# A change to a kernel

A Trainium2 kernel in Tile for eight cores. Each change is traced through the code before it is run; then its result is given, and at the end why.

## The inputs

From the reference program:

~~~python
kernel_name = 'mk_flamingo_gated_d2_seqx_r4_679b9d'
~~~

The reference program's inputs, by name, type and shape, before any split over the cores:

~~~text
x: bfloat16 [4, 1024, 256]
ctx_768: bfloat16 [4, 77, 192]
g_xattn: bfloat16 [2]
g_ffn: bfloat16 [2]
L0_xattn_Wq: bfloat16 [256, 256]
L0_xattn_bq: bfloat16 [256]
L0_xattn_Wk: bfloat16 [192, 256]
L0_xattn_bk: bfloat16 [256]
L0_xattn_Wv: bfloat16 [192, 256]
L0_xattn_bv: bfloat16 [256]
L0_xattn_Wo: bfloat16 [256, 256]
L0_xattn_bo: bfloat16 [256]
L0_ffn_Wg: bfloat16 [256, 8]
L0_ffn_W1: bfloat16 [8, 256, 1024]
L0_ffn_b1: bfloat16 [8, 1024]
L0_ffn_W2: bfloat16 [8, 1024, 256]
L0_ffn_b2: bfloat16 [8, 256]
L1_xattn_w_q: bfloat16 [256, 1024]
L1_xattn_w_kv: bfloat16 [192, 2048]
L1_xattn_w_out: bfloat16 [1024, 256]
L1_xattn_b_out: bfloat16 [256]
L1_ffn_W_in: bfloat16 [256, 1024]
L1_ffn_b_in: bfloat16 [1024]
L1_ffn_W_out: bfloat16 [1024, 256]
L1_ffn_b_out: bfloat16 [256]
~~~

## The kernel

This version passes the check below. Parts that the changes do not touch are left out, as marked.

~~~python
import contextlib
import concourse.bass as bass
import concourse.tile as tile
from concourse import mybir
from concourse.libnrt import get_dma_mask_from_physical, logical_to_physical_core_id
from concourse.kernels.custom_comms.mesh import tile_mesh_allgather_device
BF = mybir.dt.bfloat16
F32 = mybir.dt.float32
F16 = mybir.dt.float16
I32 = mybir.dt.int32
I16 = mybir.dt.int16
I8 = mybir.dt.int8
U32 = mybir.dt.uint32
ACT = mybir.ActivationFunctionType
ALU = mybir.AluOpType
AX = mybir.AxisListType
ET = mybir.EngineType
GROUPS = [list(range(8))]
KV = 77
SAFE = 128
def input_shard_spec():
    return {
        "x": (("core_a", "core_b"), "hbm", None),
        "ctx_768": (("core_a", "core_b"), None, None),
    }
def kernel(tc, ins, outs):
    nc = tc.nc
    out = outs[0]
    with (
        tc.sbuf_pool(name="const", bufs=1) as cp,
        tc.sbuf_pool(name="work", bufs=1) as wp,
        tc.sbuf_pool(name="rot", bufs=2) as rp,
        tc.psum_pool(name="psA", bufs=2) as pa,
        tc.psum_pool(name="psB", bufs=3) as pb,
        tc.psum_pool(name="psC", bufs=1) as pc,
    ):
        _body(tc, nc, ins, out, cp, wp, rp, pa, pb, pc)
def _body(tc, nc, ins, out, cp, wp, rp, pa, pb, pc):
    ins = {k: v[:] for k, v in ins.items()}
    V, S, G, T = nc.vector, nc.scalar, nc.gpsimd, nc.tensor
    def psA(dtype=F32, shape=None, name="psA"):
        return pa.tile(shape or [128, 2, 512], dtype, name=name, tag="A")
    def psB(dtype=F32, shape=None, name="psB"):
        return pb.tile(shape or [128, 512], dtype, name=name, tag="B")
    def psC(dtype=F32, shape=None, name="psC"):
        return pc.tile(shape or [128, 512], dtype, name=name, tag="C")
    def bg(n=4000):
        return tc.high_priority(offset=-n)
    def ct(shape, dtype, name):
        return cp.tile(shape, dtype, name=name)
    x_sb = ct([128, 4, 256], BF, "x_sb")
    nc.sync.dma_start(out=x_sb[:], in_=ins["x"][0].rearrange("(p c) d -> p c d", c=4))
    ctx_sb = ct([KV, 192], BF, "ctx_sb")
    nc.scalar.dma_start(out=ctx_sb[:], in_=ins["ctx_768"][0])
    def wload(name, k, n, eng=nc.sync, nm=None, cols=None, tag=None):
        src = ins[name]
        p = src.shape[0] // k
        t = cp.tile([p, k, n], BF, name=nm or name, tag=tag or nm or name)
        s = src if cols is None else src[:, cols[0]:cols[1]]
        eng.dma_start(out=t[:], in_=s.rearrange("(k p) n -> p k n", p=p))
        return t
    Wk0 = wload("L0_xattn_Wk", 2, 256, nc.scalar)
    Wq0 = wload("L0_xattn_Wq", 2, 256)
    bst0 = ct([8, 128], BF, "bst0")
    nc.scalar.dma_start(out=bst0[0:2, :], in_=ins["L0_xattn_bq"].rearrange("(m p) -> m p", p=128))
# ... lines 66 to 73 left out
    Wg = wload("L0_ffn_Wg", 2, 8)
    bb = ct([128, 3, 256], BF, "bb")
    for i, nm in enumerate(("L0_xattn_bo", "L1_xattn_b_out", "L1_ffn_b_out")):
        nc.sync.dma_start(out=bb[:, i, :], in_=ins[nm].unsqueeze(0).to_broadcast([128, 256]))
    Wq1 = wload("L1_xattn_w_q", 2, 1024)
    Wkv1 = wload("L1_xattn_w_kv", 2, 2048)
# ... lines 80 to 86 left out
    def load_experts(es):
        for e in es:
            if e % 2 == 0:
                load_experts.grp = cp.tile([128, 4, 2048], BF, name=f"mw{e}", tag=f"mw{e // 2}")
            grp = load_experts.grp
            w1 = grp[:, (e % 2) * 2, :].rearrange("p (k f) -> p k f", k=2)
            nc.sync.dma_start(out=w1, in_=ins["L0_ffn_W1"][e].rearrange("(k p) f -> p k f", p=128))
            w2 = grp[:, (e % 2) * 2 + 1, :].rearrange("p (k f) -> p k f", k=8)
            nc.sync.dma_start(out=w2, in_=ins["L0_ffn_W2"][e].rearrange("(k p) f -> p k f", p=128))
            W1.append(w1)
            W2.append(w2)
    load_experts(range(8))
    Wo1 = wload("L1_xattn_w_out", 8, 256, tag="L1_xattn_w_q")
    S.preload_act_table_set("natural_log_exp_and_others")
    ident = ct([128, 128], BF, "ident")
    G.memset(ident[:], 0.0)
    G.affine_select(out=ident[:], in_=ident[:], compare_op=ALU.not_equal, fill=1.0, base=0,
                    pattern=[[-1, 128]], channel_multiplier=1)
    ident16 = ct([128, 128], F16, "ident16")
# ... lines 106 to 128 left out
    MV = ct([128, 10, 16], BF, "MV")
# ... lines 130 to 134 left out
    U = ct([128, 128], BF, "U")
# ... lines 136 to 138 left out
    iota8 = ct([128, 8], F32, "iota8")
    G.iota(iota8[:], pattern=[[1, 8]], base=0, channel_multiplier=0, allow_small_or_imprecise_dtypes=True)
    iotas = ct([128, 256], F16, "iotas")
    G.iota(iotas[:], pattern=[[1, 256]], base=0, channel_multiplier=0, allow_small_or_imprecise_dtypes=True)
    identf = ct([128, 128], F32, "identf")
    G.tensor_copy(out=identf[:], in_=ident[:])
    zer = ct([128, 512], BF, "zer")
    V.memset(zer[:], 0.0)
    psw = psC()
    for i in range(9):
        T.matmul(psw[:], lhsT=zer[:, 0:128], rhs=zer[:], start=True, stop=True)
    def ln_tiles(nm):
        return (wp.tile([128, 4, 6], F32, name=nm + "st"), wp.tile([128, 4, 2], F32, name=nm + "mv"),
                wp.tile([128, 4], F32, name=nm + "rs"), wp.tile([128, 4], F32, name=nm + "nm"))
    def ln_stats(src, tiles, c):
        st, mv = tiles[0:2]
        V.bn_stats(out=st[:, c, :], in_=src[:, c, :])
        V.bn_aggr(out=mv[:, c, :], in_=st[:, c, :])
    ln_last = [None]
    def ln_rs(tiles, lo, hi):
        st, mv, rs, nm = tiles
        S.activation(rs[:, lo:hi], mv[:, lo:hi, 1], ACT.Ln, bias=eps[:])
        ln_last[0] = S.activation(rs[:, lo:hi], rs[:, lo:hi], ACT.Exp, scale=-0.5)
        V.scalar_tensor_tensor(out=nm[:, lo:hi], in0=mv[:, lo:hi, 0], scalar=-1.0, in1=rs[:, lo:hi],
                               op0=ALU.mult, op1=ALU.mult)
    def ln_apply(src, dst, tiles, c, eng):
        st, mv, rs, nm = tiles
        if eng == "v":
            return V.tensor_scalar(out=dst[:, c, :], in0=src[:, c, :], scalar1=mv[:, c, 0:1], scalar2=rs[:, c:c + 1],
                            op0=ALU.subtract, op1=ALU.mult)
        else:
            S.activation(dst[:, c, :], src[:, c, :], ACT.Identity, bias=nm[:, c:c + 1], scale=rs[:, c:c + 1])
    def groups(ns):
        out = []
        for i, n in enumerate(ns):
            if out and out[-1][2] == n:
                out[-1] = (out[-1][0], i + 1, n)
            else:
                out.append((i, i + 1, n))
        return out
    def cpy(eng, out, in_):
        if eng == "s":
            return S.copy(out=out, in_=in_)
        return V.tensor_copy(out=out, in_=in_)
    def transpose_half(dst, src, h, eng, bias=None, after=None):
        f16 = src.dtype == F16
        ps = psB(F16 if f16 else BF, [128, 2, 512])
        for c in range(2):
            for k in range(2):
                t = T.transpose(ps[:, k, c * 128:(c + 1) * 128], src[:, 2 * h + c, k * 128:(k + 1) * 128],
                            ident16[:] if f16 else ident[:])
        if bias is None:
            with tc.issue_after(after.ins) if after else contextlib.nullcontext():
                return t, cpy(eng, dst[:, :, h * 256:(h + 1) * 256], ps[:, :, 0:256])
        else:
# ... lines 194 to 196 left out
    def regs(engines, src, mn, mxv):
        why = "sums of at most 512 tokens of this core"
        _, vals = nc.values_load_multi_w_load_instructions(
            src, engines=engines, min_val=mn, max_val=mxv, skip_runtime_bounds_check_because=why)
        return vals
    def warm(n, t):
        ps = psC()
        for i in range(n):
            with tc.issue_after(t.ins):
                t = T.matmul(ps[:], lhsT=zer[:, 0:128], rhs=zer[:], start=True, stop=True)
        return t
    def flag(rec, nm, n=64):
        ok = wp.tile([128, n], BF, name=nm + "ok")
        r2 = rec.rearrange("p c h -> p (c h)")
        V.tensor_scalar(out=ok[:], in0=r2, scalar1=1e-30, scalar2=None, op0=ALU.is_ge)
        V.scalar_tensor_tensor(out=ok[:], in0=r2, scalar=1e25, in1=ok[:], op0=ALU.is_le, op1=ALU.mult)
        ps = psB()
        T.matmul(ps[0:1, 0:n], lhsT=ones[:, 0:1], rhs=ok[:], start=True, stop=True)
        fl = wp.tile([1, 1], I32, name=nm + "fl")
        V.tensor_reduce(out=fl[:], in_=ps[0:1, 0:n], axis=AX.X, op=ALU.min)
        return fl
    def unsafe(fl):
        return regs([ET.PE, ET.Activation, ET.DVE], fl[0:1, 0:1], 0, 128)[0] < SAFE
    def softmax_rows(sf, halves):
        n = 16 // halves
        m = wp.tile([128, 16], F32, name="gmax")
        for i in range(halves):
            o = i * 1280 // halves
            sv = sf[:, o:o + n * KV].rearrange("p (h c) -> p h c", c=KV)
            mv = m[:, i * n:(i + 1) * n]
            V.tensor_reduce(out=mv, in_=sv, axis=AX.X, op=ALU.max)
            V.tensor_tensor(out=sv, in0=sv, in1=mv.unsqueeze(2).to_broadcast([128, n, KV]), op=ALU.subtract)
            V.memset(sf[:, o + n * KV:o + 1280 // halves], 0.0)
        pb_ = wp.tile([128, 1280], BF, name="gp", tag="b8a")
        S.activation(pb_[:], sf[:], ACT.Exp)
        return pb_
    ctxT = ct([96, 2, KV], BF, "ctxT")
    psx = psB(BF, [128, 1024])
    for k in range(2):
        T.transpose(psx[0:96, k * 128:k * 128 + KV], ctx_sb[:, k * 96:(k + 1) * 96], ident[0:KV, 0:KV])
    S.copy(out=ctxT[:], in_=psx[0:96, 0:256].rearrange("p (k c) -> p k c", k=2)[:, :, 0:KV])
    V.tensor_copy(out=cpad[:, :, 256:256 + KV], in_=psx[0:96, 0:256].rearrange("p (k c) -> p k c", k=2)[:, :, 0:KV])
    psb = psB(BF, [128, 1024])
    T.transpose(psb[:, 0:8], bst0[:], ident[0:8, 0:8])
    bT0 = ct([128, 8], F32, "bT0")
    V.tensor_copy(out=bT0[:], in_=psb[:, 0:8])
    bqT, bkT, bvT = bT0[:, 0:2], bT0[:, 2:4], bT0[:, 6:8]
    ln0 = ln_tiles("ln0")
    xn0 = wp.tile([128, 4, 256], F16, name="xn0", tag="u1")
    xT0 = wp.tile([128, 2, 512], F16, name="xT0", tag="u2")
# ... lines 247 to 253 left out
    for m in range(2):
        ps = psB()
        for k in range(2):
            T.matmul(ps[:, 0:KV], lhsT=Wk0[:, k, m * 128:(m + 1) * 128], rhs=ctxT[:, k, :], start=k == 0, stop=k == 1)
        kT = rp.tile([128, KV], F16, name="kT0")
        V.tensor_scalar(out=kT[:], in0=ps[:, 0:KV], scalar1=bkT[:, m:m + 1], scalar2=None, op0=ALU.add)
        kb_last = G.tensor_tensor(out=kbd0[:, m, 0:616].rearrange("p (i c) -> p i c", c=KV),
                        in0=kT[:].unsqueeze(1).to_broadcast([128, 8, KV]),
                        in1=M0[:].unsqueeze(2).to_broadcast([128, 8, KV]), op=ALU.mult)
    qT0 = wp.tile([128, 2, 512], F16, name="qT0", tag="u3")
    for m in range(2):
        ps = psB()
        for k in range(2):
            T.matmul(ps[:], lhsT=Wq0[:, k, m * 128:(m + 1) * 128], rhs=xT0[:, k, :], start=k == 0, stop=k == 1)
        V.tensor_scalar(out=qT0[:, m, 0:256], in0=ps[:, 0:256], scalar1=bqT[:, m:m + 1], scalar2=None, op0=ALU.add)
        S.activation(qT0[:, m, 256:512], ps[:, 256:512], ACT.Identity, bias=bqT[:, m:m + 1])
    PT0 = wp.tile([128, 10, 512], BF, name="PT0", tag="pt")
    sc_mm = []
    for jj in range(5):
        ps = psA()
        for a in range(2):
            j = jj * 2 + a
            m, r = divmod(j, 5)
            sc0 = T.matmul(ps[:, a, :], lhsT=kbd0[:, m, r * 128:(r + 1) * 128], rhs=qT0[:, m, :], start=True, stop=True)
        sc_mm.append(sc0)
        S.activation(PT0[:, jj * 2:jj * 2 + 2, :], ps[:], ACT.Exp)
    hr0 = [(128 * j // KV, min(7, (128 * j + 127) // KV)) for j in range(5)]
    Vbd0 = ct([128, 10, 3, 17], F16, "Vbd0")
    for j in range(5):
# ... lines 283 to 285 left out
    for m in range(2):
        ps = psB()
        for j in range(5):
            h0, h1 = hr0[j]
            for h in range(h0, h1 + 1):
                o = 256 + 128 * j - KV * h
                for k in range(2):
                    with tc.issue_after(sc_mm[0].ins):
                        T.matmul(ps[:, j * 48 + (h - h0) * 16:j * 48 + (h - h0) * 16 + 16], lhsT=cpad[:, k, o:o + 128],
                                 rhs=Wv0[:, k, m * 128 + h * 16:m * 128 + h * 16 + 16], start=k == 0, stop=k == 1)
        pv = ps[:, 0:240].rearrange("p (j i d) -> p j i d", j=5, i=3)
        for lo, hi, n in groups([h1 - h0 + 1 for h0, h1 in hr0]):
            cpy("v", Vbd0[:, m * 5 + lo:m * 5 + hi, 0:n, 0:16], pv[:, lo:hi, 0:n, :])
    tg = ct([128, 4], F32, "tg")
    psg = psC()
    T.matmul(psg[:, 0:4], lhsT=ones[0:1, :], rhs=gr[:], start=True, stop=True)
    S.activation(tg[:], psg[:, 0:4], ACT.Exp, scale=2.0)
    V.tensor_scalar(out=tg[:], in0=tg[:], scalar1=1.0, scalar2=None, op0=ALU.add)
    V.reciprocal(tg[:], tg[:])
    V.tensor_scalar(out=tg[:], in0=tg[:], scalar1=-2.0, scalar2=1.0, op0=ALU.mult, op1=ALU.add)
    xTr = wp.tile([128, 2, 512], BF, name="xTr", tag="u5")
    for k in range(2):
        ps = psC(BF, [128, 1024])
        for c in range(4):
            T.transpose(ps[:, c * 128:(c + 1) * 128], x_sb[:, c, k * 128:(k + 1) * 128], ident[:])
        cpy("v", xTr[:, k, :], ps[:, 0:512])
    ps = psC()
    for k in range(2):
        T.matmul(ps[:, 0:8], lhsT=ones[:], rhs=Wg[:, k, :], start=k == 0, stop=k == 1)
    wgf = ct([128, 2, 8], F32, "wgf")
    wgs = ct([128, 2, 2, 8], BF, "wgs")
    V.scalar_tensor_tensor(out=wgf[:], in0=ps[:, 0:8].unsqueeze(1).to_broadcast([128, 2, 8]), scalar=-1.0 / 256.0,
                           in1=Wg[:], op0=ALU.mult, op1=ALU.add)
    V.tensor_copy(out=wgs[:, :, 0, :], in_=wgf[:])
    V.tensor_tensor(out=wgs[:, :, 1, :], in0=wgf[:], in1=wgs[:, :, 0, :], op=ALU.subtract)
    boB = ct([128, 2, 128], BF, "boB")
    V.tensor_copy(out=boB[:], in_=bT0[:, 4:6].unsqueeze(2).to_broadcast([128, 2, 128]))
    woT = ct([128, 2, 256], BF, "woT")
    ps = psC(BF, [128, 1024])
    for k in range(2):
        for m in range(2):
            T.transpose(ps[:, k * 256 + m * 128:k * 256 + (m + 1) * 128], Wo0[:, m, k * 128:(k + 1) * 128], ident[:])
    cpy("v", woT[:], ps[:, 0:512].rearrange("p (k n) -> p k n", k=2))
    ps = psC()
# ... lines 330 to 337 left out
    V.tensor_scalar(out=wwf[:], in0=ps[:, 0:16].rearrange("p (m e) -> p m e", m=2), scalar1=tg[:, 0:1], scalar2=None,
                    op0=ALU.mult)
    V.tensor_copy(out=wws[:, :, 0, :], in_=wwf[:])
    V.tensor_tensor(out=wws[:, :, 1, :], in0=wwf[:], in1=wws[:, :, 0, :], op=ALU.subtract)
    blog = ct([128, 8], F32, "blog")
    V.tensor_scalar(out=blog[:], in0=ps[:, 16:24], scalar1=tg[:, 0:1], scalar2=None, op0=ALU.mult)
# ... lines 344 to 350 left out
    on0 = wp.tile([128, 4, 256], F16, name="on0", tag="u4")
    oT0 = wp.tile([128, 2, 512], F16, name="oT0", tag="u6")
    x1 = wp.tile([128, 4, 256], F32, name="x1", tag="f1")
    wos0 = wp.tile([128, 2, 256], F16, name="wos0")
    with tc.issue_after(kb_last.ins):
        G.tensor_scalar(out=wos0[:], in0=Wo0[:], scalar1=tg[:, 0:1], scalar2=None, op0=ALU.mult)
    xh1 = wp.tile([128, 4, 256], BF, name="xh1")
    ln1 = ln_tiles("ln1")
    xTs = wp.tile([128, 2, 1280], BF, name="xTs")
    G.memset(xTs[:, :, 1024:1280], 0.0)
    rec0 = wp.tile([128, 4, 16], F32, name="rec0")
    def pv0(c):
        ps = psB()
# ... lines 364 to 372 left out
        V.tensor_tensor(out=on0[:, c, :].rearrange("p (h d) -> p h d", d=16), in0=pv[:, :, 0:16],
                        in1=rec.unsqueeze(2).to_broadcast([128, 16, 16]), op=ALU.mult)
# ... lines 375 to 384 left out
    wqT = cp.tile([128, 8, 256], BF, name="wqT", tag="wqT")
    for hf in range(2):
        ps = psB(BF, [128, 4, 256])
# ... lines 388 to 390 left out
        V.tensor_copy(out=wqT[:, hf * 4:(hf + 1) * 4, :], in_=ps[:])
    kT1 = wp.tile([128, 8, KV], BF, name="kT1")
    for hf in range(2):
        ps = psB(F32, [128, 4, 128])
# ... lines 395 to 398 left out
        V.tensor_copy(out=kT1[:, hf * 4:(hf + 1) * 4, :], in_=ps[:, :, 0:KV])
    QK = ct([128, 2, 1280], BF, "QK")
# ... lines 401 to 411 left out
    lg = wp.tile([128, 4, 8], F32, name="lg")
    mx = wp.tile([128, 4, 8], F32, name="mx")
    ix = wp.tile([128, 4, 8], U32, name="ix")
    ixf = wp.tile([128, 4, 2], F32, name="ixf")
    oh = wp.tile([128, 2, 4, 2, 8], BF, name="oh")
    sel = wp.tile([128, 2, 4, 8], BF, name="sel")
    sp = wp.tile([128, 4, 2, 8], F32, name="sp")
    sl = wp.tile([128, 4, 2], F32, name="sl")
    tots = wp.tile([128, 2, 4, 8], F32, name="tots")
    w_last, x_last = [None], [None]
    def wo0(c):
        ps = x1p[:, c, :]
        for k in range(2):
            t = T.matmul(ps, lhsT=oT0[:, k, c * 128:(c + 1) * 128], rhs=wos0[:, k, :], start=False, stop=k == 1,
                         skip_group_check=True)
        return t
    fl0 = []
    gt = wp.tile([128, 4, 2], F32, name="gt")
    oif = wp.tile([128, 8, 8], F32, name="oif")
    V.memset(oif[:, :, 4], 0.0)
    oi = wp.tile([128, 72], I32, name="oi")
    cntf = wp.tile([128, 8], F32, name="cntf")
    Pm = wp.tile([128, 4, 256], BF, name="Pm", tag="u1")
    A0 = wp.tile([128, 4, 2, 256], BF, name="A0")
    def attend(flagged):
        for c in range(4):
            pv0(c)
            if flagged and c == 3:
                fl0.append(flag(rec0[:], "f0"))
            if c % 2:
                transpose_half(oT0, on0, c // 2, None, bvT)
    attend(True)
    with tc.If(unsafe(fl0[0])):
        for c in range(4):
            sf = wp.tile([128, 1280], F32, name="gs", tag="b8c")
            for m in range(2):
                for a in range(2):
                    ps = psB()
                    T.matmul(ps[:, 0:308], lhsT=qT0[:, m, c * 128:(c + 1) * 128], rhs=kbd0[:, m, a * 308:(a + 1) * 308],
                             start=True, stop=True)
                    V.tensor_scalar(out=sf[:, m * 640 + a * 308:m * 640 + (a + 1) * 308], in0=ps[:, 0:308],
                                    scalar1=1e4, scalar2=-1e4, op0=ALU.min, op1=ALU.max)
            pb_ = softmax_rows(sf, 2)
            for m in range(2):
                ps = psB(BF, [128, 1024])
                for j in range(5):
                    T.transpose(ps[:, j * 128:(j + 1) * 128], pb_[:, (m * 5 + j) * 128:(m * 5 + j + 1) * 128], ident[:])
                V.tensor_copy(out=PT0[:, m * 5:m * 5 + 5, c * 128:(c + 1) * 128],
                              in_=ps[:, 0:640].rearrange("p (j t) -> p j t", j=5))
        attend(False)
    Vbd1 = ct([128, 10, 3, 64], BF, "Vbd1")
    hr = []
    for j in range(10):
        hr.append((128 * j // KV, min(15, (128 * j + 127) // KV)))
    def values1(j0, n, eng, after=None):
        ps = psA(F32, [128, 4, 256]) if n == 4 else psB(F32, [128, 2, 256])
        for j in range(j0, j0 + n):
            h0, h1 = hr[j]
            for h in range(h0, h1 + 1):
                o = 256 + 128 * j - KV * h
                for k in range(2):
                    with tc.issue_after(w_last[0].ins):
                        t = T.matmul(ps[:, j - j0, (h - h0) * 64:(h - h0 + 1) * 64], lhsT=cpad[:, k, o:o + 128],
                                     rhs=Wkv1[:, k, 1024 + h * 64:1024 + (h + 1) * 64], start=k == 0, stop=k == 1)
        w_last[0] = t
        def store(after):
            for lo, hi, m in groups([hr[j][1] - hr[j][0] + 1 for j in range(j0, j0 + n)]):
                with tc.issue_after(after.ins) if after else contextlib.nullcontext():
                    cpy(eng, Vbd1[:, j0 + lo:j0 + hi, 0:m, :], ps[:, lo:hi, 0:m * 64].rearrange("p j (i d) -> p j i d", d=64))
        return store
    def route():
        for c in range(4):
            for k in range(2):
                for i in range(2):
                    T.matmul(psl[:, c * 8:c * 8 + 8], lhsT=oT0[:, k, c * 128:(c + 1) * 128], rhs=wws[:, k, i, :],
                             start=False, stop=c + k + i == 5, skip_group_check=True)
        for c in range(4):
            w_last[0] = wo0(c)
        values1(0, 4, "s")(None)
        V.tensor_tensor(out=lg[:], in0=psl[:, 0:32].rearrange("p (c e) -> p c e", e=8),
                        in1=blog[:].unsqueeze(1).to_broadcast([128, 4, 8]), op=ALU.add)
# ... lines 493 to 496 left out
        V.tensor_copy(out=ixf[:], in_=ix[:, :, 0:2])
# ... lines 498 to 500 left out
        sl_ = V.tensor_tensor(out=sel[:], in0=oh[:, :, :, 0, :], in1=oh[:, :, :, 1, :], op=ALU.add)
        psp = psB()
        T.matmul(psp[:, 0:32], lhsT=U[:], rhs=sel[:, 0].rearrange("p c e -> p (c e)"), start=True, stop=False)
        T.matmul(psp[:, 0:32], lhsT=ones[:], rhs=sel[:, 1].rearrange("p c e -> p (c e)"), start=False, stop=True)
        w_last[0] = T.matmul(psp[:, 32:96], lhsT=ones[:], rhs=sel[:].rearrange("p i c e -> p (i c e)"), start=True, stop=True)
        for c in range(4):
            with tc.issue_after(sl_.ins):
                ln_stats(x1p, ln1, c)
            if c % 2:
                ln_rs(ln1, c - 1, c + 1)
        V.tensor_tensor(out=sp[:], in0=oh[:, 0], in1=psp[:, 0:32].rearrange("p (c e) -> p c e", e=8).unsqueeze(2)
                        .to_broadcast([128, 4, 2, 8]), op=ALU.mult)
        V.tensor_reduce(out=sl[:], in_=sp[:], axis=AX.X, op=ALU.add)
        S.copy(out=tots[:], in_=psp[:, 32:96].rearrange("p (i c e) -> p i c e", i=2, c=4))
        values1(4, 2, "s")(ln_last[0])
        w_last[0] = warm(4, w_last[0])
        for c in range(4):
            for i in range(2):
                V.tensor_scalar(out=A0[:, c, i, :], in0=iotas[:], scalar1=sl[:, c, i:i + 1], scalar2=None, op0=ALU.is_equal)
            x_last[0] = S.activation(xh1[:, c, :], x1p[:, c, :], ACT.Identity, bias=ln1[3][:, c:c + 1], scale=ln1[2][:, c:c + 1])
        V.tensor_tensor(out=gt[:], in0=mx[:, :, 0:2], in1=ln1[2][:].unsqueeze(2).to_broadcast([128, 4, 2]), op=ALU.mult)
        S.activation(gt[:], gt[:], ACT.Exp, scale=-1.0)
        G.tensor_copy(out=oif[:, :, 0:4], in_=tots[:, 1].rearrange("p c e -> p e c"))
# ... lines 524 to 528 left out
        for c in range(4):
            G.tensor_tensor(out=Pm[:, c, :], in0=A0[:, c, 0, :], in1=A0[:, c, 1, :], op=ALU.add)
    psb = psC(BF, [128, 1024])
    T.transpose(psb[:, 0:88], bst[:], ident[0:88, 0:88])
    bT = ct([128, 88], F32, "bT")
    V.tensor_copy(out=bT[:], in_=psb[:, 0:88])
    route()
    gcp = []
    for c in range(4):
        ps = psB(F32, [128, 2, 256]) if c < 3 else psC(F32, [128, 2, 256])
        for d in range(2):
            for i in range(2):
                with tc.issue_after(w_last[0].ins):
                    g_mm = T.matmul(ps[:, d, :], lhsT=xh1[:, c, d * 128:(d + 1) * 128], rhs=A0[:, c, i, :], start=i == 0,
                                    stop=i == 1)
        gcp.append(cpy("vsvs"[c], xTs[:, :, c * 256:(c + 1) * 256], ps[:]))
    w_last[0] = g_mm
    v1out = values1(6, 4, "v")
    with tc.issue_after(gcp[3].ins):
        tld = S.preload_act_table_set("gelu_apprx_tanh_and_others")
    cnt_pe = regs([ET.PE], oi[0:1, 64:72], 1, 512)
    cnt_act = regs([ET.Activation], oi[0:1, 64:72], 1, 512)
    cnt_v = regs([ET.DVE], oi[0:1, 64:72], 1, 512)
    yTs = wp.tile([128, 2, 1664], BF, name="yTs", tag="pt")
    yTe = [wp.tile([128, 2, 512 + 128], BF, name=f"yTe{i}", tag=f"y{i}") for i in range(2)]
    xes = [cp.tile([128, 2, 512 + 128], BF, name=f"xe{i}", tag=("kbd0", "Vbd0", "xe2")[i]) for i in range(3)]
    for t in yTe:
        G.memset(t[:], 0.0)
    gs = wp.tile([128, 8], F32, name="gs8")
    last_xcp0 = [None]
    def gates():
        with tc.issue_after(last_xcp0[0].ins):
            V.tensor_scalar(out=gt[:], in0=gt[:], scalar1=1.0, scalar2=None, op0=ALU.add)
        V.reciprocal(gt[:], gt[:])
        gb = wp.tile([128, 4, 2], BF, name="gb")
        V.tensor_copy(out=gb[:], in_=gt[:])
        ps = psC()
        for c in range(4):
            for j in range(2):
                for i in range(2):
                    T.matmul(ps[:, c * 2 + j:c * 2 + j + 1], lhsT=A0[:, c, i, j * 128:(j + 1) * 128], rhs=gb[:, c, i:i + 1],
                             start=i == 0, stop=i == 1)
        V.tensor_scalar(out=gs[:], in0=ps[:, 0:8], scalar1=tg[:, 2:3], scalar2=None, op0=ALU.mult)
    hTs = {}
    cm_last = [None]
    y_last, pe_last = [None], [None]
    def begin(e):
# ... lines 576 to 583 left out
        if e == 0:
            last_xcp0[0] = xcp
            v1out(xcp)
            for h in range(2):
                with tc.issue_after(xcp.ins):
                    cpy("v", x1[:, 2 * h:2 * h + 2, :], x1p[:, 2 * h:2 * h + 2, :])
        hT = wp.tile([128, 8, 512], BF, name="hTe", tag="b8c" if e % 2 == 0 else "b8a")
        return dict(e=e, sp=sp_, sa=sa_, sv=sv_, xe=xe, hT=hT)
    def ffn1(st, f):
        e = st["e"]
        ps = psB()
        for k in range(2):
            pe_last[0] = T.matmul(ps[:].shape_from_register(st["sp"]), lhsT=W1[e][:, k, f * 128:(f + 1) * 128],
                     rhs=st["xe"][:, k, 0:512].shape_from_register(st["sp"]), start=k == 0, stop=k == 1)
        return S.activation(st["hT"][:, f, :].shape_from_register(st["sa"]), ps[:].shape_from_register(st["sa"]),
                            ACT.Gelu_apprx_tanh, bias=b1T[:, e * 8 + f:e * 8 + f + 1])
    def ffn2(st, f):
        e = st["e"]
        if f == 0:
            st["ps"] = psA()
        for d in range(2):
            cm_last[0] = T.matmul(st["ps"][:, d, :].shape_from_register(st["sp"]), lhsT=W2[e][:, f, d * 128:(d + 1) * 128],
                     rhs=st["hT"][:, f, :].shape_from_register(st["sp"]), start=f == 0, stop=f == 7)
    def finish(st):
        e, ps = st["e"], st["ps"]
        off = regs([ET.DVE], oi[0:1, e * 8:e * 8 + 8], 0, 384)
        ye = yTe[e % 2]
        for d in range(2):
            V.tensor_scalar(out=ye[:, d, 0:512].shape_from_register(st["sv"]),
                            in0=ps[:, d, :].shape_from_register(st["sv"]),
                            scalar1=b2T[:, e * 2 + d:e * 2 + d + 1], scalar2=None, op0=ALU.add)
        for c in range(4):
            y_last[0] = V.tensor_copy(out=yTs[:, :, bass.ds(off[c] + c * 384, 128)], in_=ye[:, :, bass.ds(off[4 + c], 128)])
    b1T, b2T, binT = bT[:, 0:64], bT[:, 64:80], bT[:, 80:88]
    def scale_tiles(nm):
        return ct([128, 8], F32, nm + "sc"), ct([128, 8], F32, nm + "iv")
    def scales(sc, iv):
        V.tensor_scalar(out=iv, in0=iv, scalar1=1e-8, scalar2=None, op0=ALU.max)
        V.reciprocal(sc, iv)
        V.tensor_scalar(out=sc, in0=sc, scalar1=127.0, scalar2=None, op0=ALU.mult)
        V.tensor_scalar(out=iv, in0=iv, scalar1=1.0 / 127.0, scalar2=None, op0=ALU.mult)
    wos, woi = scale_tiles("wo")
    wis, wii = scale_tiles("wi")
    wiq8 = ct([128, 8, 256], I8, "wiq8")
    wi_ps = [None]
    def wi_part(i):
        hf = i // 2
        if i % 2 == 0:
            ps = wi_ps[0] = psC(BF, [128, 4, 256])
            for f in range(4):
                for k in range(2):
                    T.transpose(ps[:, f, k * 128:(k + 1) * 128], Win[:, k, (hf * 4 + f) * 128:(hf * 4 + f + 1) * 128], ident[:])
            for f in range(4):
                V.tensor_reduce(out=wii[:, hf * 4 + f:hf * 4 + f + 1], in_=ps[:, f, :], axis=AX.X, op=ALU.max,
                                apply_absolute_value=True)
            scales(wis[:, hf * 4:hf * 4 + 4], wii[:, hf * 4:hf * 4 + 4])
        else:
            ps = wi_ps[0]
            for f in range(4):
                V.tensor_scalar(out=wiq8[:, hf * 4 + f, :], in0=ps[:, f, :], scalar1=wis[:, hf * 4 + f:hf * 4 + f + 1],
                                scalar2=None, op0=ALU.mult)
    def wo_part(hf):
        fs = slice(hf * 4, (hf + 1) * 4)
        for f in range(hf * 4, hf * 4 + 4):
            with tc.issue_after(y_last[0].ins):
                V.tensor_reduce(out=woi[:, f:f + 1], in_=Wout[:, f, :], axis=AX.X, op=ALU.max, apply_absolute_value=True)
        scales(wos[:, fs], woi[:, fs])
    wiq = cp.tile([128, 8, 256], BF, name="wiq", tag="wqT")
# ... lines 652 to 654 left out
    PgT = wp.tile([128, 4, 2, 128], BF, name="PgT", tag="u3")
    def aside(e):
        if e in (0, 1, 3, 4):
            wi_part((0, 1, 0, 2, 3)[e])
        if e in (6, 7):
            c0 = (e - 6) * 2
            ps = psC(BF, [128, 4, 256])
            for c in (c0, c0 + 1):
                for j in range(2):
                    T.transpose(ps[:, c - c0, j * 128:(j + 1) * 128], Pm[:, c, j * 128:(j + 1) * 128], ident[:])
            for c in (c0, c0 + 1):
                for j in range(2):
                    V.tensor_scalar(out=PgT[:, c, j, :], in0=ps[:, c - c0, j * 128:(j + 1) * 128],
                                    scalar1=gs[:, c * 2 + j:c * 2 + j + 1], scalar2=None, op0=ALU.mult)
        if e == 7:
            with tc.issue_after(last_xcp[0].ins):
                for c in range(4):
                    G.tensor_copy(out=x1h[:, c, :], in_=x1[:, c, :])
                    g = G.tensor_tensor(out=x1l[:, c, :], in0=x1[:, c, :], in1=x1h[:, c, :], op=ALU.subtract)
            g_last[0] = g
            with tc.issue_after(g.ins):
                for hf in range(2):
                    g_last[0] = G.tensor_copy(out=wiq[:, hf * 4:(hf + 1) * 4, :], in_=wiq8[:, hf * 4:(hf + 1) * 4, :])
    x1h = wp.tile([128, 4, 256], BF, name="x1h", tag="u5")
    x1l = wp.tile([128, 4, 256], BF, name="x1l", tag="u6")
# ... lines 680 to 692 left out
        aside(e)
        prev = cur
    x2 = x1
    xn2 = wp.tile([128, 4, 256], BF, name="xn2", tag="u1")
    xT2 = wp.tile([128, 2, 512], BF, name="xT2", tag="u2")
    ln2 = ln_tiles("ln2")
    oT1 = cp.tile([128, 4, 8, 128], BF, name="oT1", tag="mw1")
    on1 = cp.tile([128, 4, 1024], BF, name="on1", tag="mw3")
    x3 = wp.tile([128, 4, 256], F32, name="x3", tag="xTs")
    rec1 = wp.tile([128, 4, 16], F32, name="rec1")
    xn3 = wp.tile([128, 4, 256], BF, name="xn3", tag="u4")
    xT3 = wp.tile([128, 2, 512], BF, name="xT3", tag="u6")
    ln3 = ln_tiles("ln3")
    am4 = wp.tile([128, 4], F32, name="am4")
    with tc.issue_after(last_gelu.ins):
        S.preload_act_table_set("natural_log_exp_and_others")
    def combine(c):
        ps = psB(BF, [128, 2, 512])
        for j in range(2):
            for d in range(2):
                T.transpose(ps[:, j, d * 128:(d + 1) * 128],
                            yTs[:, d, c * 384 + j * 128:c * 384 + (j + 1) * 128], ident[:])
        ys = rp.tile([128, 2, 256], BF, name="ys")
        cpy("svsv"[c], ys[:], ps[:, :, 0:256])
        return ys
    def combine2(c, ys):
        po = x2p[:, c, :]
        T.matmul(po, lhsT=ident[:], rhs=x1h[:, c, :], start=True, stop=False)
        T.matmul(po, lhsT=ident[:], rhs=x1l[:, c, :], start=False, stop=False)
        for j in range(2):
            cm_last[0] = T.matmul(po, lhsT=PgT[:, c, j, :], rhs=ys[:, j, :], start=False, stop=j == 1)
        ln_stats(x2p, ln2, c)
    PT1s = {}
    def scores1(c):
        PT1 = rp.tile([128, 10, 128], BF, name="PT1")
        ps = psA(F32, [128, 8, 128])
        ps2 = psB()
        for j in range(10):
            o = ps[:, j, :] if j < 8 else ps2[:, (j - 8) * 128:(j - 7) * 128]
            for k in range(2):
                T.matmul(o, lhsT=QK[:, k, j * 128:(j + 1) * 128], rhs=xT2[:, k, c * 128:(c + 1) * 128],
                         start=k == 0, stop=k == 1)
        S.activation(PT1[:, 0:8, :], ps[:], ACT.Exp, scale=0.125)
        S.activation(PT1[:, 8:10, :], ps2[:, 0:256].rearrange("p (j t) -> p j t", j=2), ACT.Exp, scale=0.125)
        PT1s[c] = PT1
    def pv1(c, pool=psC):
        pv1_norm(c, *pv1_mm(c, pool))
    def pv1_mm(c, pool):
        PT1 = PT1s[c]
        ps = psA()
        pd = pool()
        parts = []
        for j in range(10):
            h0, h1 = hr[j]
            for b in range(2):
                lo, hi = max(h0, 8 * b), min(h1, 8 * b + 7)
                if lo <= hi:
                    parts.append((j, b, lo, hi, h0))
        for b in range(2):
            pp = [p for p in parts if p[1] == b]
            for i, (j, _, lo, hi, h0) in enumerate(pp):
                T.matmul(ps[:, b, (lo - 8 * b) * 64:(hi + 1 - 8 * b) * 64], lhsT=PT1[:, j, :],
                         rhs=Vbd1[:, j, lo - h0:hi + 1 - h0, :].rearrange("p i d -> p (i d)"),
                         start=i == 0, stop=i == len(pp) - 1, skip_group_check=True)
        for j in range(10):
            h0, h1 = hr[j]
            T.matmul(pd[:, h0:h1 + 1], lhsT=PT1[:, j, :], rhs=MV[:, j, h0:h1 + 1],
                     start=j == 0, stop=j == 9, skip_group_check=True)
        return ps, pd
    def pv1_norm(c, ps, pd):
        rec = rec1[:, c, :]
        V.reciprocal(rec, pd[:, 0:16])
        for b in range(2):
            V.tensor_tensor(out=on1[:, c, b * 512:(b + 1) * 512].rearrange("p (h d) -> p h d", d=64),
                            in0=ps[:, b, :].rearrange("p (h d) -> p h d", d=64),
                            in1=rec[:, b * 8:(b + 1) * 8].unsqueeze(2).to_broadcast([128, 8, 64]), op=ALU.mult)
    def tr1(c):
        pt = psB(BF, [128, 1024])
        for m in range(8):
            T.transpose(pt[:, m * 128:(m + 1) * 128], on1[:, c, m * 128:(m + 1) * 128], ident[:])
        for b in range(2):
            S.copy(out=oT1[:, c, b * 4:(b + 1) * 4, :], in_=pt[:, b * 512:(b + 1) * 512].rearrange("p (m t) -> p m t", m=4))
    def wo1(c):
        po = psB()
        T.matmul(po[:, 0:256], lhsT=ident[:], rhs=bb[:, 1, :], start=True, stop=False)
        for m in range(8):
            T.matmul(po[:, 0:256], lhsT=oT1[:, c, m, :], rhs=Wo1[:, m, :], start=False, stop=m == 7)
        V.scalar_tensor_tensor(out=x3[:, c, :], in0=po[:, 0:256], scalar=tg[:, 1:2], in1=x2[:, c, :],
                               op0=ALU.mult, op1=ALU.add)
        ln_stats(x3, ln3, c)
        ln_rs(ln3, c, c + 1)
        ln_apply(x3, xn3, ln3, c, "svsv"[c])
        V.tensor_reduce(out=am4[:, c:c + 1], in_=xn3[:, c, :], axis=AX.X, op=ALU.max, apply_absolute_value=True)
    warm(4, cm_last[0])
    x2p = psA(F32, [128, 4, 256])
    ysl = [combine(0), combine(1), combine(2)]
    combine2(0, ysl[0])
    combine2(1, ysl[1])
    ysl.append(combine(3))
    ln_rs(ln2, 0, 2)
    combine2(2, ysl[2])
    warm(2, cm_last[0])
    combine2(3, ysl[3])
    warm(2, cm_last[0])
    for h in range(2):
        if h:
            ln_rs(ln2, 2, 4)
        for c in (2 * h, 2 * h + 1):
            y_last[0] = ln_apply(x2p, xn2, ln2, c, "sv"[c % 2])
        transpose_half(xT2, xn2, h, "vs"[h])
    for h in range(2):
        S.copy(out=x2[:, 2 * h:2 * h + 2, :], in_=x2p[:, 2 * h:2 * h + 2, :])
    ps = psA(BF, [128, 2, 1024])
    for k in range(2):
        for f in range(8):
            with tc.issue_after(cm_last[0].ins):
                T.transpose(ps[:, k, f * 128:(f + 1) * 128], wiq[:, f, k * 128:(k + 1) * 128], ident[:])
        S.copy(out=WinQ[:, k, :], in_=ps[:, k, :])
    every = cp.tile([128, 4, 7 * 256], BF, name="every", tag="mw0")
    pair = every[:, 2:4, :].rearrange("p a n -> p (a n)").rearrange("p (r c d) -> p r c d", r=7, c=2)
    parts = [every[:, c, :].rearrange("p (r d) -> p r d", r=7) for c in range(2)] + [pair[:, :, c, :] for c in range(2)]
    for c in range(4):
        with tc.issue_after(g_last[0].ins):
            G.memset(every[:, c], 0.0)
    for hf in range(2):
        wo_part(hf)
    for f in range(8):
        G.tensor_tensor(out=woq8[:, f, :], in0=Wout[:, f, :], in1=wos[:, f:f + 1].to_broadcast([128, 256]), op=ALU.mult)
        G.tensor_tensor(out=woq[:, f, :], in0=woq8[:, f, :], in1=woi[:, f:f + 1].to_broadcast([128, 256]), op=ALU.mult)
    def attend1(cs):
        for c in cs:
            sf = wp.tile([128, 1280], F32, name="gs", tag="b8c")
            for lo, hi in ((0, 1024), (1024, 1232)):
                ps = psA()
                for a in range(lo, hi, 512):
                    n = min(512, hi - a)
                    for k in range(2):
                        T.matmul(ps[:, (a - lo) // 512, 0:n], lhsT=xT2[:, k, c * 128:(c + 1) * 128], rhs=QK[:, k, a:a + n],
                                 start=k == 0, stop=k == 1)
                V.tensor_scalar(out=sf[:, lo:hi], in0=ps[:].rearrange("p a n -> p (a n)")[:, 0:hi - lo], scalar1=0.125,
                                scalar2=None, op0=ALU.mult)
            pb_ = softmax_rows(sf, 1)
            ps = psA(BF, [128, 2048])
            for j in range(10):
                T.transpose(ps[:, j * 128:(j + 1) * 128], pb_[:, j * 128:(j + 1) * 128], ident[:])
            PT1 = rp.tile([128, 10, 128], BF, name="PT1")
            V.tensor_copy(out=PT1[:], in_=ps[:, 0:1280].rearrange("p (j t) -> p j t", j=10))
            PT1s[c] = PT1
            pv1(c, psB)
            tr1(c)
            wo1(c)
    scores1(0)
    scores1(1)
    pv1(0)
    scores1(2)
    tr1(0)
    pv1(1)
    wo1(0)
    scores1(3)
    tr1(1)
    pv1(2)
    wo1(1)
    tr1(2)
    fla = flag(rec1[:, 0:2], "fa", 32)
    pv3 = pv1_mm(3, psC)
    with tc.If(unsafe(fla), preferred_fallthrough_block=False):
        attend1((0, 1))
    pv1_norm(3, *pv3)
    wo1(2)
    tr1(3)
    fl1 = flag(rec1[:, 2:4], "f1", 32)
    wo1(3)
    def core_max(col, nm):
        ps = psB()
        t = T.transpose(ps[0:1, 0:128], col, identf[:])
        return t, V.tensor_reduce(out=mines[nm][:, 0:1], in_=ps[0:1, 0:128], axis=AX.X, op=ALU.max)
    amc = wp.tile([128, 1], F32, name="amc")
    def amax3():
        V.tensor_reduce(out=amc[:], in_=am4[:], axis=AX.X, op=ALU.max)
        transpose_half(xT3, xn3, 0, "s")
        core_max(amc[:], "cx")
        xl = transpose_half(xT3, xn3, 1, "s")[1]
        with tc.issue_after(xl.ins):
            S.preload_act_table_set("gelu_and_others")
    with tc.If(unsafe(fl1), preferred_fallthrough_block=False) as cond:
        attend1((2, 3))
        amax3()
    with cond.Else():
        amax3()
    def chip_send(nm):
        every = wp.tile([1, 8, 8], F32, name=nm + "every")
        tile_mesh_allgather_device(tc, every[:], mines[nm][:], "R p f -> S p R f", replica_groups=GROUPS)
        return every
    def chip_recv(every, nm, t=None, v=None, post=0):
        sc = wp.tile([1, 3], F32, name=nm + "gm")
        with tc.issue_after(v.ins) if v else contextlib.nullcontext():
            V.tensor_reduce(out=sc[:, 2:3], in_=every[:], axis=AX.XY, op=ALU.max)
        V.tensor_scalar(out=sc[:, 1:2], in0=sc[:, 2:3], scalar1=1e-8, scalar2=1.0 / 32767.0, op0=ALU.max, op1=ALU.mult)
        V.reciprocal(sc[:, 0:1], sc[:, 1:2])
        ps = psB()
        with tc.issue_after(t.ins) if t else contextlib.nullcontext():
            t = T.matmul(ps[:, 0:2], lhsT=onesf[:], rhs=sc[:, 0:2], start=True, stop=True)
        warm(post, t)
        am = wp.tile([128, 2], F32, name=nm + "am")
        V.tensor_copy(out=am[:], in_=ps[:, 0:2])
        return am[:, 0:1], am[:, 1:2]
    ex = chip_send("cx")
    sx, sxi = chip_recv(ex, "cx", post=3)
    xq16 = wp.tile([128, 2, 512], I16, name="xq16", tag="u3")
    xq = wp.tile([128, 2, 512], BF, name="xq", tag="u5")
    for k in range(2):
        V.tensor_scalar(out=xq16[:, k, :], in0=xT3[:, k, :], scalar1=sx[:], scalar2=None, op0=ALU.mult)
        V.tensor_copy(out=xq[:, k, :], in_=xq16[:, k, :])
    gsc = wp.tile([128, 8], F32, name="gsc")
    V.tensor_scalar(out=gsc[:], in0=wii[:], scalar1=sxi[:], scalar2=None, op0=ALU.mult)
    hh = cp.tile([128, 16, 512], BF, name="hh", tag="mw2")
    hid, hq = hh[:, 0:8, :], hh[:, 8:16, :]
    hm = wp.tile([128, 8], F32, name="hm")
    for f in range(8):
        ps = psB()
        for k in range(2):
            tl = T.matmul(ps[:], lhsT=WinQ[:, k, f * 128:(f + 1) * 128], rhs=xq[:, k, :], start=k == 0, stop=k == 1)
        S.activation(hid[:, f, :], ps[:], ACT.Gelu, bias=binT[:, f:f + 1], scale=gsc[:, f:f + 1])
        V.tensor_reduce(out=hm[:, f:f + 1], in_=hid[:, f, :], axis=AX.X, op=ALU.max, apply_absolute_value=True)
    hmc = wp.tile([128, 1], F32, name="hmc")
    V.tensor_reduce(out=hmc[:], in_=hm[:], axis=AX.X, op=ALU.max)
    warm(4, tl)
    t0, v0 = core_max(hmc[:], "ch")
    eh = chip_send("ch")
    sh, shi = chip_recv(eh, "ch", warm(12, t0), v0, post=4)
    x3b = x3
    for c in range(4):
        G.tensor_tensor(out=x3b[:, c, :], in0=x3[:, c, :], in1=tgb[:, 2, :], op=ALU.add)
    tgh = wp.tile([128, 1], F32, name="tgh")
    V.tensor_tensor(out=tgh[:], in0=tg[:, 3:4], in1=shi[:], op=ALU.mult)
    hq16 = wp.tile([128, 8, 512], I16, name="hq16", tag="b8c")
    for c in range(4):
        ck = slice(c * 128, (c + 1) * 128)
        V.tensor_scalar(out=hq16[:, :, ck], in0=hid[:, :, ck], scalar1=sh[:], scalar2=None, op0=ALU.mult)
        cpy("vsvs"[c], hq[:, :, ck], hq16[:, :, ck])
    ov = out[:].rearrange("b s d -> (b s) d").rearrange("(r p c) d -> p r c d", r=8, c=4)
    fin = wp.tile([128, 4, 256], BF, name="fin", tag="u4")
    for c in range(4):
        ps = psB()
        for f in range(8):
            T.matmul(ps[:, 0:256], lhsT=hq[:, f, c * 128:(c + 1) * 128], rhs=woq[:, f, :], start=f == 0, stop=f == 7)
        V.scalar_tensor_tensor(out=fin[:, c, :], in0=ps[:, 0:256], scalar=tgh[:], in1=x3b[:, c, :],
                               op0=ALU.mult, op1=ALU.add)
        nc.scalar.dma_start(out=ov[:, 0, c, :], in_=fin[:, c, :])
    with tc.collective(replica_groups=GROUPS, shared_outs=[every[:]], sems=4) as cc:
        for arm in tc.SwitchCoreId([ET.Pool], n=128):
            base = arm.logical - arm.logical % 8
# ... lines 945 to 962 left out
~~~

## The check

Each version is built for the chip and then run in the instruction-level simulator with its race detector on. The run must end, and the outputs must be finite and agree with the reference within bounds. A version can fail by a data race, a semaphore race, a deadlock, NaN or inf, wrong values, a read of memory that it has not written, or a refusal by the build. The simulator fills memory that was never written with NaN and refuses most reads of bytes that still belong to an earlier tile. Tile gives a tile its slot at its first write; tiles of one tag take their slots in the order in which the code first writes them, while other ready work may be reordered; a deadlock over slots is found when the kernel is built.

## Change 1, to the kernel above

~~~diff
--- before.py
+++ after.py
@@ -819,7 +819,7 @@
     for f in range(8):
         G.tensor_tensor(out=woq8[:, f, :], in0=Wout[:, f, :], in1=wos[:, f:f + 1].to_broadcast([128, 256]), op=ALU.mult)
         G.tensor_tensor(out=woq[:, f, :], in0=woq8[:, f, :], in1=woi[:, f:f + 1].to_broadcast([128, 256]), op=ALU.mult)
-    def attend1(cs):
+    def attend1(cs, out):
         for c in cs:
             sf = wp.tile([128, 1280], F32, name="gs", tag="b8c")
             for lo, hi in ((0, 1024), (1024, 1232)):
@@ -835,12 +835,13 @@
             ps = psA(BF, [128, 2048])
             for j in range(10):
                 T.transpose(ps[:, j * 128:(j + 1) * 128], pb_[:, j * 128:(j + 1) * 128], ident[:])
-            PT1 = rp.tile([128, 10, 128], BF, name="PT1")
+            PT1 = wp.tile([128, 10, 128], BF, name="PT1f")
             V.tensor_copy(out=PT1[:], in_=ps[:, 0:1280].rearrange("p (j t) -> p j t", j=10))
             PT1s[c] = PT1
             pv1(c, psB)
             tr1(c)
-            wo1(c)
+            if c in out:
+                wo1(c)
     scores1(0)
     scores1(1)
     pv1(0)
@@ -849,15 +850,16 @@
     pv1(1)
     wo1(0)
     scores1(3)
+    fla = flag(rec1[:, 0:2], "fa", 32)
     tr1(1)
-    pv1(2)
+    pv2 = pv1_mm(2, psC)
+    with tc.If(unsafe(fla), preferred_fallthrough_block=False):
+        attend1((0, 1), (0,))
+        V.memset(rec1[:, 2, :], 0.0)
+    pv1_norm(2, *pv2)
     wo1(1)
     tr1(2)
-    fla = flag(rec1[:, 0:2], "fa", 32)
-    pv3 = pv1_mm(3, psC)
-    with tc.If(unsafe(fla), preferred_fallthrough_block=False):
-        attend1((0, 1))
-    pv1_norm(3, *pv3)
+    pv1(3)
     wo1(2)
     tr1(3)
     fl1 = flag(rec1[:, 2:4], "f1", 32)
@@ -875,7 +877,7 @@
         with tc.issue_after(xl.ins):
             S.preload_act_table_set("gelu_and_others")
     with tc.If(unsafe(fl1), preferred_fallthrough_block=False) as cond:
-        attend1((2, 3))
+        attend1((2, 3), (2, 3))
         amax3()
     with cond.Else():
         amax3()
~~~

### Trace

1. Hunks in the diff's order.
   - `attend1(cs, out)` gains a parameter.
   - Inside it, `PT1` moves from pool `rot` (2 slots) to `work` (1 slot) under the name "PT1f", and `wo1(c)` runs only for `c in out`.
   - `fla = flag(rec1[:, 0:2], ...)` moves up behind `scores1(3)`.
   - `pv1(2)` is split into `pv1_mm(2, psC)` and `pv1_norm(2, ...)` around the If. The If calls `attend1((0, 1), (0,))` and clears `rec1[:, 2, :]`. `wo1(1)` and `tr1(2)` follow it, and `pv1(3)` is whole again.
   - The last call becomes `attend1((2, 3), (2, 3))`.
   - Touched: `rec1`, `on1`, `oT1`, `x3`, `PT1s`, and PSUM tags A, B and C.

2. New parameter name. `out` hides the `_body` variable `out` inside `attend1` only. The later `ov = out[:].rearrange(...)` sits in `_body` and still sees the output tensor. Nothing in `attend1` needed the outer name.

3. Does the moved flag read something unwritten? `flag` reads `rec1[:, 0:2]`. Rows 0 and 1 are written by `V.reciprocal(rec, pd[:, 0:16])` in `pv1(0)` and `pv1(1)`, both of which come before the new place. Its PSUM tile is one of tag B's three, drained by the `tensor_reduce` into `fl`. The names "faok" and "fafl" are still used once each. Every read has its writer ahead.

4. `PT1` slots in `rot`, two of them.
   - `scores1(0)` takes slot 0 and `scores1(1)` slot 1. `scores1(2)` takes slot 0 after `pv1(0)` has read it, and `scores1(3)` slot 1 after `pv1(1)`.
   - At the new If, `PT1s[2]` has had its matmuls written ahead of the If, but `PT1s[3]` is still live, because `pv1(3)` comes later.
   - Would the If's two `PT1` tiles then ask for the slot of chunk 3 and wait for ever? The changed line is `PT1 = wp.tile([128, 10, 128], BF, name="PT1f")`, so no `rot` slot is requested there.
   - `PT1s[c] = PT1` replaces entries 0 and 1 only, so `pv1(3)` still picks up the tile of `scores1(3)`.

5. The single "PT1f" slot. Trip c=0 writes it with `V.tensor_copy`, and `pv1(0, psB)` reads it in both matmul loops. Trip c=1 writes next and needs only those matmuls finished, which do not depend on trip 1. The second If repeats this with c=2, then c=3, after the first If's readers. No reader outside an If holds it: after the first If only `PT1s[3]` is read, and that is a `rot` tile. Growth is 10*128*2 = 2,560 bytes per partition. Allocations are left out at lines 66 to 73, 80 to 86 and 106 to 128, so the total cannot be formed; it remains a residual doubt.

6. PSUM tag A, two slots of 4 KiB (two banks each).
   - `pv1_mm(2, psC)` first-writes its `ps` before the If and keeps it until `pv1_norm(2)` after it. One slot is left.
   - In the branch, trip 0 takes A for columns 0 to 1024 (drained by `tensor_scalar` into `sf`), A for 1024 to 1232 (drained likewise), A for the transposes ([128,2048] BF, 4 KiB, drained by the copy into "PT1f"), and A for `pv1` (drained by the `on1` multiplies). Each is drained before the next is written, so one slot serves, and trip 1 does the same.
   - `scores1(3)` was written ahead and is drained by its `Exp`.

7. Tag C has one slot, held by `pd` of chunk 2 over the If. Does the branch ask for C? `pv1(c, psB)` sends its `pd` to B, and `softmax_rows`, `tr1` and `wo1` ask for no C. After the If, `pv1_norm(2, *pv2)` drains C, and only then in code order does `pv1(3)` ask for it by default. Tag B in the branch holds `pd`, then `pt`, then `po`, each drained in turn, within three.

8. Held accumulations. Chunk 2's groups use `start=i == 0` or `start=j == 0` and end with `stop` before the If. The branch's matmuls write other tiles and so other banks; the Trainium skill's PSUM page limits the clearing by a first matmul to its own bank and quadrants. Chunk 2's sums survive for `pv1_norm`.

9. Is `wo1(1)` done the right number of times? The call order is `wo1(0)`, If, `wo1(1)`. On the taken path, `tr1(1)` in the branch rewrites `oT1[:, 1]`, then the later `wo1(1)` reads it. On the other path it reads what the earlier `tr1(1)` wrote. Chunk 0 was already projected, so the branch repeats `wo1(0)`, and `x3[:, 0, :]`, its statistics and `am4[:, 0:1]` are overwritten from the unchanged `x2`. Chunks 2 and 3 in the second If keep both `wo1` calls, as needed.

10. The memset. `V.memset(rec1[:, 2, :], 0.0)` is an SBUF fp32 write of 16 elements on VectorE, one of the engines that `unsafe` loads. Could zeros reach the multiply or `fl1`? `pv1_norm(2)` then writes the whole row with `V.reciprocal(rec, pd[:, 0:16])`, and `flag(rec1[:, 2:4], ...)` runs after that and after `pv1(3)`. The skill warns that same-engine program order alone does not make a read after write safe on VectorE; these are tracked tile accesses, so Tile supplies the waits. Zero is overwritten on both paths.

11. Other tags in the branch: `sf` uses "b8c" and `pb_` uses "b8a", last used by `hTe` tiles whose `ffn2` reads precede `combine`, and `hq16` comes later. `xT2` and `QK` are intact. Activations in the branch are `Exp`, `Ln` and `Identity`/copy, with the `natural_log_exp_and_others` set preloaded; the gelu preload still sits in `amax3`.

12. Weighing. The riskiest new access is the branch running while `PT1s[3]` is live and A and C each hold chunk 2. It is closed by `wp.tile(..., name="PT1f")`, by `pv1(c, psB)` and by the one free A slot. Row 2's zeros are closed by the reciprocal. The remaining doubt is the 2,560 bytes against an unformed total. The forecast is that the version should pass.

Verdict before the run: it passes the check (chance of passing: 79 in 100).

### Result

The version deadlocked.

~~~text
concourse.bass_interp.DeadlockException: Deadlock detected!
Tile psC_2616 (needed by I-2628, InstMatmult from kernel.py::759) is waiting for a slot of tag 'C' of pool 'psC' (bufs=1); all of that tag's slots are held by psC_2402.
Tile psA_2431 (needed by I-2429, BassTileConditionalBlock from kernel.py::856) is waiting for a slot of tag 'A' of pool 'psA' (bufs=2); only 1 of that tag's slots is held (by psA_2401), but this control-flow block can't start until as many are free as its body uses.
If the tiles on a line above must be live at the same time, raise bufs= for their tag or give some of them another tag.
Core 0, ins I-2583, InstReciprocal from kernel.py::764 deadlocked waiting for instruction I-2582, InstMemset from kernel.py::858 to complete in instruction I-2583
Core 0, ins I-2584, InstTensorTensor from kernel.py::766 deadlocked waiting for instruction I-2583, InstReciprocal from kernel.py::764 to complete in instruction I-2584
Core 0, ins I-2585, InstTensorTensor from kernel.py::766 deadlocked waiting for instruction I-2583, InstReciprocal from kernel.py::764 to complete in instruction I-2585
Core 0, ins I-2585, InstTensorTensor from kernel.py::766 deadlocked waiting for instruction I-2584, InstTensorTensor from kernel.py::766 to start in instruction I-2585
Core 0, ins I-2587, InstMatmult from kernel.py::777 deadlocked waiting for instruction I-2572, InstMatmult from kernel.py::772 to start in instruction I-2587
Core 0, ins I-2588, InstMatmult from kernel.py::779 deadlocked waiting for instruction I-2580, InstTensorCopy from kernel.py::774 to complete in instruction I-2588
Core 0, ins I-2588, InstMatmult from kernel.py::779 deadlocked waiting for instruction I-2572, InstMatmult from kernel.py::772 to start in instruction I-2588
Core 0, ins I-2588, InstMatmult from kernel.py::779 deadlocked waiting for instruction I-2587, InstMatmult from kernel.py::777 to start in instruction I-2588
[cut]
~~~

## Trying a fix

The If at line 856 (I-2429) cannot start until tag A has as many free slots as its body uses. One of two is held, by `psA_2401` of `pv1_mm(2, psC)`, so the body needs both. `pv1_norm(2)` drains that tile, but its reciprocal I-2583 (line 764) waits for memset I-2582 (line 858), inside the block: a cycle. `psC_2402`, chunk 2's `pd`, stays held too, so `psC_2616` of `pv1(3)` (I-2628, line 759) waits; the list is cut. In the passing kernel nothing in the branch touched row 3 of `rec1`, so `pv1_norm(3)` could be scheduled before the block. The added `V.memset(rec1[:, 2, :], 0.0)` takes that freedom from chunk 2. One repair is to untie `pv1_norm(2)` from the block. Deleting the memset suffices, since the reciprocal overwrites the whole row anyway.

~~~diff
--- before.py
+++ after.py
@@ -856,5 +856,4 @@
     with tc.If(unsafe(fla), preferred_fallthrough_block=False):
         attend1((0, 1), (0,))
-        V.memset(rec1[:, 2, :], 0.0)
     pv1_norm(2, *pv2)
     wo1(1)
~~~

Without the memset the branch writes only chunks 0 and 1 of `rec1` and `on1`, so `pv1_norm(2)` can run first and free both A and C. The block then finds two A slots, asks for no C, and uses "PT1f" rather than a `rot` slot while `PT1s[3]` lives. Both paths still fill row 2 before `fl1`. What remains is the 2,560 bytes of "PT1f" against an unknown total, a small risk. Chance of passing: 90 in 100.

The patched version was refused by the build.

~~~text
(TensorTensor: I-2186)Source Kernel "test_kernel:timed_kernel"File "kernel.py",line 820 [ERROR] [NCC_EBIR028] Integer TensorTensor operation mult requires matching dtypes for all operands, got in0=bfloat16 in1=float32 out=int8 - All operands of an integer TensorTensor operation on Pool must have the same dtype. Shift operations are the exception where in1 (shift amount) must be uint32.
~~~

### A second try, on top of the first

The first try's cause held: neither the slots nor the block at line 856 is named any more, and a build refusal shows instead. I-2186, the `G.tensor_tensor` at line 820, multiplies bf16 `Wout` by fp32 `wos` into int8 `woq8`. On Pool the build counts that as an integer TensorTensor and wants one dtype for all operands. The change did not write this line; the deadlock had kept the refusal out of sight. Line 821 mixes int8 `woq8` with fp32 `woi` in the same form. This repair quantises without a mixed integer TensorTensor. `wi_part` already writes int8 `wiq8` by `V.tensor_scalar` with an fp32 scalar, `wiq` is widened from int8 by `G.tensor_copy`, and `wos0` scales bf16 by `G.tensor_scalar`; those three forms replace the two lines.

~~~diff
--- before.py
+++ after.py
@@ -818,6 +818,7 @@
         wo_part(hf)
     for f in range(8):
-        G.tensor_tensor(out=woq8[:, f, :], in0=Wout[:, f, :], in1=wos[:, f:f + 1].to_broadcast([128, 256]), op=ALU.mult)
-        G.tensor_tensor(out=woq[:, f, :], in0=woq8[:, f, :], in1=woi[:, f:f + 1].to_broadcast([128, 256]), op=ALU.mult)
+        V.tensor_scalar(out=woq8[:, f, :], in0=Wout[:, f, :], scalar1=wos[:, f:f + 1], scalar2=None, op0=ALU.mult)
+        G.tensor_copy(out=woq[:, f, :], in_=woq8[:, f, :])
+        G.tensor_scalar(out=woq[:, f, :], in0=woq[:, f, :], scalar1=woi[:, f:f + 1], scalar2=None, op0=ALU.mult)
     def attend1(cs, out):
         for c in cs:
~~~

No integer TensorTensor remains at the two lines, and each replacement has a printed model in this kernel. Values at most 127 in size are exact in bf16, so widening `woq8` before scaling loses nothing, if `woq` is likely bf16 like `hq`. The new risks are eight more VectorE instructions, which take no slot, an in-place scaling that Tile orders, and a further refusal in a left-out line. The space total is still unformed. Chance of passing: 80 in 100.

The patched version passed the check.

The run confirms that the two patches together pass; on a chip the patched version was not run. Deleting the memset cures the cycle and gives up only that write. "the deadlock had kept the refusal out of sight" is not the whole account: the kernel before the change has line 820 and passed. Why only the first patched version was refused stays open. Line 821 was never tested alone, and `woq`'s dtype was guessed.

## Why change 1 failed

A block is a unit: by the message, it "can't start until as many are free as its body uses". A slot held across it by a tile that its body does not use must therefore be freed before it or be left over beside the body's count, and an access inside the block that the releasing code must follow rules out the first.

The build refusal after the first try has its own rule, also from the message: an integer TensorTensor on Pool, other than a shift, must have one dtype for all operands.

On a chip. The build stops while the instructions are being ordered, so no program exists and nothing reaches a chip.

The trace in hindsight. Step 6 went wrong: "Each is drained before the next is written, so one slot serves". It counted A tiles live at one instant, as if a block took slots one by one like straight code. The several `psA()` calls per trip of `attend1`, against a two-slot tag with one held, were printed.

Step 10 saw the other half, that `pv1_norm(2)` rewrites the row cleared by the memset, but asked only whether the values and the waits between the two were right, not whether that order lets the norm free its slot in time. Step 7 closed C on code order alone. Step 12 repeated step 6 with "the one free A slot", while its doubt, the space for "PT1f", was no obstacle: the patched version keeps that tile and passes.

To carry over. When a change holds a tile that the block's body does not use across a Tile If, and the releasing code must follow an access inside it, add the held slots to all the slots that the block's body uses for that tag (at most `bufs`, since its tiles reuse them) and compare the sum with `bufs`.
